# A change to a kernel

A Trainium2 kernel in raw Bass. Each change is traced through the code before it is run; then its result is given, and at the end why.

## The inputs

From the reference program:

~~~python
kernel_name = 'mk_xattn_ffn_d1_seqx_r4_6466b8'
~~~

The reference program's inputs, by name, type and shape:

~~~text
x: float32 [16, 128, 512]
ctx_2048: float32 [16, 128, 512]
L0_xattn_Wq: float32 [512, 512]
L0_xattn_Wk: float32 [128, 512]
L0_xattn_Wv: float32 [128, 512]
L0_xattn_Wfc: float32 [512, 512]
L0_xattn_bfc: float32 [512]
L0_ffn_w_gating: float32 [2, 512, 2048]
L0_ffn_w_linear: float32 [2048, 512]
~~~

## The kernel

This version passes the check below. Parts that the changes do not touch are left out, as marked.

~~~python
from contextlib import ExitStack
import concourse.bass as bass
from concourse import mybir
F32 = mybir.dt.float32
F32R = mybir.dt.float32r
F16 = mybir.dt.float16
BF16 = mybir.dt.bfloat16
FP8 = mybir.dt.float8e4
ALU = mybir.AluOpType
ACT = mybir.ActivationFunctionType
AX_X = mybir.AxisListType.X
AX_XY = mybir.AxisListType.XY
P = 128
D = 512
KT = D // P
BATCHES = 16
SEQ = 128
NB = 2
TOK = NB * SEQ
NP = BATCHES // NB
RING = 4 * NB
HEADS, GROUPS, HD = 32, 8, 16
HPG = HEADS // GROUPS
PAIRS = GROUPS // 2
HIDDEN = 2048
HT = HIDDEN // P
EPS = 1e-5
FP8_MAX = 240.0
QUARTER = HD ** -0.5
TILES = NB * GROUPS
LAG = 3
PBUF = LAG + 1
P32BUF = 3
VPARTS = 3
VW = VPARTS * HD + 1
UHEADS = 2 * HPG
USES = HEADS // UHEADS
SUMS = NB * USES
CHUNK = 1024
MAX_ROWS = 2
SROWS = 96
SBANKS = 2 * HPG
UH = 2
UNITS = HT // UH
W_KV, W_Q, W_FC, W_GATE, W_LIN = 0, 1, 3, 5, 5 + HT
CHUNKS = W_LIN + HT // 2
STAGES = 3
W_PLACE = ["q0", "q1", "q2", "st0", "st1", "st2", "x4", "x6", "l0", "g0", "g1", "l1"]
W_FREE = len(W_PLACE)
W_PLACE += ["st0", "st1", "st2", "x6", "l0", "g0", "g1", "l1", "st0"]
W_PLACE += ["x6", "st1", "st2", "st0", "st1", "st2", "st0", "st1"]
W_DVE = [7, 8, 9, 10, 15, 16, 17, 18, 19, 20, 27, 28]
W_AHEAD = 2
W_CLAMPED = [c for c in range(W_GATE, CHUNKS) if c not in W_DVE]
CLAMP_SLOTS = ((9,), ())
CAST_SLOTS = ((3, 5, 11), ())
DVE_SLOTS = ((5, 6, 8, 10), (2, 4, 6, 8, 11, 13), (1, 3))
CLAMPS_UP = ((0, 1, 2), tuple(range(6)))
W_LOADS = ((range(W_FREE, 17), (), (), range(17, 21)), (range(21, 24), (24,), (25, 26), (27, 28)))
W_PARTS = (1, 1, 1, 1, 1)
WARM = 28
BUSY = dict(max=12, first=2, xn=5, xT=6, early=1, max2=8, unit=2, row=8)
SLOTS = TILES + LAG + 1
S_MAX = 3
S_K = {True: (0, 1), False: (0, 1)}
S_V = {True: (1, 2), False: (2, 3)}
S_X = {True: (3, 4), False: (5, 6)}
S_Q = {True: tuple(range(5, 13)), False: tuple(range(8, 16))}
M_UNIT = {True: 1, False: 5}
S_EARLY = {True: {n: 1 for n in range(13, 20)}, False: {15: 1, 16: 1, 17: 1, 18: 2}}
M_EARLY = {True: {n: 1 for n in range(14, 20)}, False: {16: 1, 17: 1, 18: 1}}
EARLY_BANK = ("G1", "T0", "T1")
BIAS_UNIT = (0, 0)
S_NORM = 0
CTX_UNIT = (0, 1, UNITS - 3)
CHAIN_E = dict(turn=0, project=(4, 5, 6, 7), residual=8, rstd=8, norm=9, turn2=13)
CHAIN_0 = dict(turn=-2, project=(-2,) * KT, residual=1, rstd=1, norm=2, turn2=7)
CHAIN_OUT = dict(turn=12, project=(14, 15, 16, 17), residual=-2, rstd=-2, norm=-2, turn2=-2)
CHAIN_LAST = dict(turn=13, project=(15, 16, 17, 18), residual=20, rstd=19, norm=-2, turn2=-1)
def down_slots(p):
    return [(0, NB * (p - 2)), (GROUPS + 1, NB * (p - 2) + 1)] if p >= 2 else []
def chain_in_e(b):
    return b % NB == 1 and b < BATCHES - 1
def score_range(p, k):
    return range(SBANKS - 1 + k, SBANKS + k + (k == UNITS - 1)) if p == 0 else range(2 * k, 2 * k + 2)
def up_chain(p):
    return NB * p + (p == NP - 1)
def chains(p):
    got = ([(CHAIN_OUT, 0)] if p == 0 else []) + ([(CHAIN_0, 0)] if p == 1 else []) + ([(CHAIN_E, NB * p - 1)] if p else [])
    return got + ([(CHAIN_LAST, BATCHES - 2)] if p == NP - 1 else [])
def early_bank(q, i, s):
    return EARLY_BANK[s] if q >= 2 and i == 0 and s < len(EARLY_BANK) else None
# ... lines 93 to 115 left out
BANK_AT, BANK_USER = bank_sequence()
def xattn_ffn_kernel(nc, x_d, ctx_d, w_d, bfc_d, out_d):
    ctx = ExitStack()
    with ctx:
        def sb(name, shape, dt):
            return ctx.enter_context(nc.sbuf_tensor(name, shape, dt))
        def sem(name):
            return ctx.enter_context(nc.semaphore(name))
# ... lines 124 to 128 left out
        with nc.sbuf_tensor("raw_l", [P, 2, CHUNK], F32) as raw_l:
            pass
        wlin8 = sb("wlin8", [P, HT, D], FP8)
# ... lines 132 to 139 left out
        xr = sb("xr", [P, RING, D], F32)
# ... lines 141 to 145 left out
        with nc.sbuf_tensor("act8_last", [P, HT, NB, SEQ], FP8) as act8_last:
            pass
        kmask = sb("kmask", [P, PAIRS, 2, TOK], F32R)
        with nc.sbuf_tensor("raw", [P, PAIRS, CHUNK], F32) as raw:
# ... lines 150 to 166 left out
        with nc.sbuf_tensor("raw_g", [P, 2, CHUNK], F32) as raw_g:
# ... lines 168 to 170 left out
        prod = sb("prod", [P, 2, UH * TOK], BF16)
        act8 = sb("act8", [P, HT, NB, SEQ], FP8)
        bn1 = sb("bn1", [P, NB, 6], F32)
        mv1 = sb("mv1", [P, NB, 2], F32)
# ... lines 175 to 180 left out
        bank = [ctx.enter_context(nc.psum_tensor(f"bank{i}", [P, D], F32)) for i in range(8)]
        A, T, O, G = bank[0:2], bank[2:4], bank[4:6], bank[6:8]
        bank_named = {f"{name}{n}": pair[n] for name, pair in (("A", A), ("T", T), ("O", O), ("G", G)) for n in range(2)}
        up_bank = [(G[0], G[1]), (O[0], O[1])]
        x_in = [sem(f"x_in{r}") for r in range(RING)]
        c_in = sem("c_in")
        w_in = {name: sem(f"w_in_{name}") for name in dict.fromkeys(W_PLACE)}
# ... lines 188 to 190 left out
        m_stacked = [sem(f"m_stacked{i}") for i in range(NB)]
        stored = [sem(f"stored{r}") for r in range(RING)]
        parity_ok, filled, consts, sel_in, zeroed, ident8_ok = (
            sem("parity_ok"), sem("filled"), sem("consts"), sem("sel_in"), sem("zeroed"), sem("ident8_ok"))
# ... lines 195 to 213 left out
        gate_done, ff_done, ff_ok, gelu_ok, prod_ok, act_ok = (
            sem("gate_done"), sem("ff_done"), sem("ff_ok"), sem("gelu_ok"), sem("prod_ok"), sem("act_ok"))
        lin_done, out_ok = sem("lin_done"), sem("out_ok")
        def tok(i):
            return slice(i * SEQ, (i + 1) * SEQ)
        def act_tile(r):
            return act8_last if r == NP - 1 else act8
        def chunk_place(c):
            name = W_PLACE[c]
            if name[0] == "s":
                return stage[:, int(name[2]), :]
            if name[0] in "qlg":
                return {"q": raw, "l": raw_l, "g": raw_g}[name[0]][:, int(name[1]), :]
            r = int(name[1])
            return xr[:, r:r + 2, :].rearrange("p b n -> p (b n)")
        def chunk_fp8(c):
            if c < W_LIN:
                return wgate8[:, c - W_GATE, :, :, :].rearrange("p k a n -> p (k a n)")
            h = 2 * (c - W_LIN)
            return wlin8[:, h:h + 2, :].rearrange("p h n -> p (h n)")
        def chunk_in(c):
            return w_in[W_PLACE[c]], 16 * W_PLACE[:c + 1].count(W_PLACE[c])
        def chunk_free(c):
            if c < W_GATE:
                return w_lo[c], W_PARTS[c]
            return (w_cast, W_CLAMPED.index(c) + 1) if c in W_CLAMPED else (w_conv, W_DVE.index(c) + 1)
        def last_of(name):
            return max(c for c in range(CHUNKS) if W_PLACE[c] == name)
# ... lines 242 to 254 left out
        def bank_of(*key):
            if key[0] == "S" and early_bank(*key[1:]):
                return bank_named[early_bank(*key[1:])]
            return bank_named[BANK_AT[key]]
        def m_bank(q, i):
            return T[1] if q and i == 0 else bank_of("M", q, i)
        def early_done(q, name):
            return TILES * q + EARLY_BANK.index(name) + 1
        def project_source(q, part):
            if q == 0:
                return ks[:, 1, :, :, :].rearrange("p (u h) a n -> p u (h a) n", u=2)[:, part, :, :]
            return cx[:, part, :, :]
        def chain_banks(b):
            if b == 0:
                return (G[0], G[0], G[0])
            if b == BATCHES - 2:
                return (A[0], A[1], A[0])
            return (G[1], G[1], G[1]) if chain_in_e(b) else (T[0], T[1], T[0])
        def lin_bank(b):
            if b >= BATCHES - 2 * NB:
                return A[b % 2]
            return G[0]
        def root2(b):
            return chain_banks(b)[1][:, NB:NB + 1]
        block = ctx.enter_context(nc.Block())
        @block.sync
        def _(sp):
            def load_chunk(c):
                before = [e for e in range(c) if W_PLACE[e] == W_PLACE[c]]
                if before:
                    sp.wait_ge(*chunk_free(before[-1]))
                sp.dma_start(chunk_place(c), w_d[c]).then_inc(chunk_in(c)[0], 16)
            def load_x(q):
                for b in (NB * q, NB * q + 1):
                    r = b % RING
                    if b >= RING:
                        sp.wait_ge(stored[r], 16 * (b // RING))
                    elif f"x{r - r % 2}" in W_PLACE:
                        sp.wait_ge(*chunk_free(last_of(f"x{r - r % 2}")))
                    sp.dma_start(xr[:, r, :], x_d[b]).then_inc(x_in[r], 16)
            def load_ctx(q):
                if q:
                    sp.wait_ge(c_lo, 2 * q)
                sp.dma_start(cin[:, :, :], ctx_d[q]).then_inc(c_in, 16)
            def mask_k(q):
                sp.wait_ge(k_hi, 2 * (q + 1))
                sp.wait_ge(s_done, TILES * q)
                for hp in range(PAIRS):
                    rows = slice(32 * hp, 32 * hp + 32)
                    sp.dma_start(kmask[rows, hp, :, :].bitcast(F32), khl[rows, 0, :, :].bitcast(F32)).then_inc(k_masked, 16)
            def stack_k(q, hp):
                if hp == 0:
                    sp.wait_ge(k_lo, 2 * (q + 1))
                    if q >= 2:
                        sp.wait_ge(st_done, TILES * (q - 1))
                for slot, part in enumerate((0, 0, 1)):
                    sp.dma_start(ks[32 * slot:32 * slot + 32, q % 2, hp, :, :].bitcast(F32),
                                 khl[32 * hp:32 * hp + 32, part, :, :].bitcast(F32)).then_inc(k_stacked, 16)
            def stack_q(q, hp):
                if hp == (0 if q else PAIRS // 2):
                    sp.wait_ge(q_lo, 2 * (q + 1))
                    if q:
                        sp.wait_ge(st_done, TILES * q)
                    else:
                        for c in range(W_KV, W_FC):
                            sp.wait_ge(*chunk_free(c))
                if q == 0:
                    sp.wait_ge(wk_lo, 1)
                for slot, part in enumerate((0, 1, 0)):
                    sp.dma_start(qs[32 * slot:32 * slot + 32, hp, :, :].bitcast(F32),
                                 cq[32 * hp:32 * hp + 32, part, :, :].bitcast(F32)).then_inc(q_stacked[hp], 16)
            def stack_max(q, i):
                sp.wait_ge(mrow_ok, NB * q + i + 1)
                n = PAIRS * HPG
                sp.dma_start(qs[SROWS:SROWS + MAX_ROWS, :, :, tok(i)].rearrange("r a j k -> r (a j) k").bitcast(F32),
                             mrow[0:MAX_ROWS * n, i, :].bitcast(F32)).then_inc(m_stacked[i], 16)
            def store(b):
                sp.wait_ge(out_ok, b + 1)
                sp.dma_start(out_d[b], xr[:, b % RING, :]).then_inc(stored[b % RING], 16)
            load_ctx(0)
            load_chunk(W_KV)
            load_x(0)
            for c in range(W_Q, W_FC):
                load_chunk(c)
            sp.dma_start(bias[:, :], bfc_d.partition_broadcast(P)).then_inc(b_in, 16)
            for c in range(W_FC, W_GATE):
                load_chunk(c)
# ... lines 342 to 349 left out
            for hp in range(PAIRS):
                sp.wait_ge(q_stacked[hp], 16 * 3)
            for c in range(W_GATE + W_AHEAD, W_FREE):
                if c == W_GATE + W_AHEAD + STAGES:
                    stack_max(0, 1)
                load_chunk(c)
            for p in range(NP):
                q = p + 1
                downs = down_slots(p)
                if p:
                    stack_max(p, 1)
                if q < NP:
                    mask_k(q)
                    for c in W_LOADS[p][0] if p < 2 else ():
                        load_chunk(c)
                    if p == 0:
                        load_ctx(q + 1)
                        load_x(q + 1)
                    for hp in range(PAIRS):
                        stack_k(q, hp)
                    if p and q + 1 < NP:
                        load_ctx(q + 1)
                    for c in W_LOADS[p][1] if p < 2 else ():
                        load_chunk(c)
                for at, b in downs[:1]:
                    store(b)
                if q < NP:
                    for hp in range(PAIRS):
                        stack_q(q, hp)
                for at, b in downs[1:]:
                    store(b)
                if p and q + 1 < NP:
                    load_x(q + 1)
                for c in W_LOADS[p][2] if p < 2 else ():
                    load_chunk(c)
                if p and q < NP:
                    stack_max(q, 0)
                if p == 0:
                    sp.wait_ge(m_stacked[0], 32)
                for c in W_LOADS[p][3] if p < 2 else ():
                    load_chunk(c)
            for b in range(BATCHES - 2 * NB, BATCHES):
                store(b)
            for r in range(RING):
                sp.wait_ge(stored[r], 16 * (BATCHES // RING))
        @block.tensor
        def _(pe):
            def three(out, a, b, first, last):
                pe.matmul(out, a[1], b[0], start=first, stop=False)
                pe.matmul(out, a[0], b[1], start=False, stop=False)
                return pe.matmul(out, a[0], b[0], start=False, stop=last)
            def take_bank(*key):
                if BANK_USER[key]:
                    pe.wait_ge(*bank_free(BANK_USER[key]))
            def warm_up():
                pe.wait_ge(consts, 1)
                for _ in range(WARM):
                    pe.transpose(O[1][:, 0:P], ident[:, :], ident[:, :])
            def keep_busy(out, n):
                for _ in range(n):
                    pe.transpose(out[:, 0:P], ident[:, :], ident[:, :])
            def project_k(q, lo, hi):
                if lo == 0:
                    if q == 0:
                        pe.wait_ge(wk_lo, 1)
                    pe.wait_ge(c_lo, 2 * (q + 1))
                    take_bank("K", q)
                for k in range(lo, hi):
                    mm = three(bank_of("K", q)[:, 0:TOK], [wk[:, p, k, :] for p in range(2)],
                               [cx[:, p, k, :] for p in range(2)], k == 0, k == KT - 1)
                if hi == KT:
                    mm.then_inc(k_done, 1)
            def project_v(q, b):
                if b == 0:
                    if q == 0:
                        pe.wait_ge(*chunk_free(W_KV))
                    take_bank("V", q)
                out = bank_of("V", q)[:, 2 * P * b:2 * P * b + 2 * P]
                for k in range(KT):
                    for part in (1, 0):
                        mm = pe.matmul(out, cx[:, part, k, tok(b)], wv[:, k, :, :].rearrange("p a n -> p (a n)"),
                                       start=k == 0 and part == 1, stop=k == KT - 1 and part == 0)
                if b == NB - 1:
                    mm.then_inc(v_done, 1)
            def turn_x(q, i):
                if q == 0 and i == 0:
                    pe.wait_ge(consts, 1)
                if q in (1, 2) and i == 0:
                    take_bank("X", q, i)
                    keep_busy(bank_of("X", q, i), BUSY["xn"])
                pe.wait_ge(xn_ok, NB * q + i + 1)
                take_bank("X", q, i)
                for k in range(KT):
                    mm = pe.transpose(bank_of("X", q, i)[:, k * P:(k + 1) * P], xn[:, i, k * P:(k + 1) * P], ident[:, :])
                mm.then_inc(xT_done, 1)
            def project_q(q, j, lo, hi):
                h = j // 2
# ... lines 447 to 454 left out
                for k in range(lo, hi):
                    if q == 0 and j == 0 and k % 2 == 0:
                        pe.wait_ge(*chunk_free(W_Q + k // 2))
                    mm = three(out, [wq[:, p, k, j * P:(j + 1) * P] for p in range(2)],
                               [project_source(q, p)[:, k, :] for p in range(2)], k == 0, k == KT - 1)
                if j % 2 and hi == KT:
                    mm.then_inc(q_done, 1)
            def scores(q, i, s):
                j, half = divmod(s, 2)
# ... lines 464 to 476 left out
            def turn_max(q, i):
                if q == 0 and i == 0:
                    take_bank("M", q, i)
                    keep_busy(m_bank(q, i), BUSY["max"])
                if q == 1 and i == 0:
                    keep_busy(G[1], BUSY["max2"])
                pe.wait_ge(max_ok, TILES * q + SBANKS * (i + 1))
                if i or q == 0:
                    take_bank("M", q, i)
                elif q >= 2:
                    pe.wait_ge(x1_ok, NB * (q - 1) + 1)
                pe.transpose(m_bank(q, i)[:, 0:P], mneg[:, i, :].bitcast(F32), ident[:, :]).then_inc(mT_done, 1)
            def scores_t(p, n):
# ... lines 490 to 500 left out
                elif p >= 2:
                    if n == 0:
                        pe.wait_ge(x2T_ok, NB * (p - 1) + 1)
                    else:
                        pe.wait_ge(x1_ok, NB * (p - 1) + 1)
                rows = slice(0, SROWS + MAX_ROWS)
                pe.matmul(T[n % 2][:, :], ks[rows, p % 2, g // 2, g % 2, tok(i)], qs[rows, g // 2, :, tok(i)],
                          start=True, stop=True).then_inc(st_done, 1)
            def weigh_values(p, n):
# ... lines 510 to 513 left out
                if n % 2 == 0:
                    if m >= 2:
                        pe.wait_ge(ao_ok, SUMS * p + m - 1)
                    elif p >= 2:
                        pe.wait_ge(gelu_ok, UNITS * (p - 1))
                        pe.wait_ge(ff_ok, UNITS * (p - 1))
                    elif p:
                        pe.wait_ge(ao_ok, SUMS * p - 1 + m)
                pe.wait_ge(plo_ok, TILES * p + n + 1)
                for j in range(HPG):
                    c = (HPG * (n % 2) + j) * VW
                    out = O[m % 2][:, c:c + VW]
                    pe.matmul(out, plo[:, (TILES * p + n) % PBUF, j * SEQ:(j + 1) * SEQ], vt[:, p % 2, i, g, :],
                              start=True, stop=False)
                    mm = pe.matmul(out, phi[:, (TILES * p + n) % PBUF, j * SEQ:(j + 1) * SEQ], vt[:, p % 2, i, g, :],
                                   start=False, stop=True)
                mm.then_inc(pv_done, 1)
            def turn_out(b):
                p = b // NB
                if b == BATCHES - 2:
                    pe.wait_ge(mrow_ok, BATCHES)
                elif b and not chain_in_e(b):
                    pe.wait_ge(phi_ok, TILES * (p + 1) - 1)
                    if p + 1 < NP:
                        pe.wait_ge(max_ok, early_done(p + 1, "T0"))
                elif b >= NB:
                    pe.wait_ge(ff_ok, UNITS * p - 1)
                pe.wait_ge(ao_ok, USES * (b + 1))
                for k in range(KT):
                    mm = pe.transpose(chain_banks(b)[0][:, k * P:(k + 1) * P], ao[:, b % NB, k * P:(k + 1) * P], ident[:, :])
                mm.then_inc(aoT_done, 1)
            def project_out(b, lo, hi):
                if lo == 0:
                    if b == 0:
                        pe.wait_ge(*chunk_free(W_FC))
                        pe.wait_ge(*chunk_free(W_FC + 1))
                    if b == BATCHES - 2:
                        pe.wait_ge(mrow_ok, BATCHES)
                    elif b and not chain_in_e(b):
                        pe.wait_ge(phi_ok, TILES * (b // NB + 1))
# ... lines 554 to 558 left out
                for k in range(lo, hi):
                    mm = three(chain_banks(b)[1][:, :], [aoT[:, h, k, :] for h in range(2)],
                               [wfc[:, h, k, :] for h in range(2)], k == 0, k == KT - 1)
                if hi == KT:
                    mm.then_inc(fc_done, 1)
            def turn_x2(b):
                if b == 0:
                    pe.wait_ge(ident8_ok, 1)
                if b == 0 or chain_in_e(b):
                    pe.wait_ge(x1_ok, b + 1)
                pe.wait_ge(xn2_ok, b + 1)
                for k in range(KT):
                    mm = pe.matmul(chain_banks(b)[2][:, k * P:(k + 1) * P], xn2[:, k * P:(k + 1) * P], ident8[:, :],
                                   start=True, stop=True)
                mm.then_inc(x2T_done, 1)
            def up(r, v, part):
                u = UNITS * r + v
                out = up_bank[u % 2][part]
                if part == 0:
                    if r == 0:
                        for c in range(W_GATE + UH * v, W_GATE + UH * (v + 1)):
                            pe.wait_ge(*chunk_free(c))
                    if v == 0:
                        pe.wait_ge(x2T_ok, NB * (r + 1))
                if v >= 2 or r == NP - 1:
                    pe.wait_ge(ff_ok if part else gelu_ok, u - 1)
                elif v == 1:
                    pe.wait_ge(ao_ok, SUMS * (r + 2) - 1 + part)
                else:
                    if r and not part:
                        pe.wait_ge(out_ok, NB * r)
                    if part and r + 2 < NP:
                        pe.wait_ge(max_ok, early_done(r + 2, "G1"))
                pair = slice(NB * (r % 2), NB * (r % 2) + NB)
                for h in range(UH):
                    for kk in range(KT):
                        mm = pe.matmul(out[:, h * TOK:(h + 1) * TOK], wgate8[:, UH * v + h, kk, part, :], x2T[:, pair, kk, :],
                                       start=kk == 0, stop=kk == KT - 1)
                mm.then_inc(ff_done if part else gate_done, 1)
            def down(b, lo, hi):
                if lo == 0:
                    if b >= BATCHES - NB:
                        pe.wait_ge(out_ok, b - 1)
                    elif b >= BATCHES - 2 * NB:
                        pe.wait_ge(*((x1_ok if b % NB else x2T_ok), BATCHES - 1))
                    elif b % NB:
                        pe.wait_ge(out_ok, b)
                    else:
                        pe.wait_ge(gelu_ok, UNITS * (b // NB + 1) - 1)
                pe.wait_ge(act_ok, UNITS * (b // NB) + hi // UH)
                if b == 0:
                    for c in range(W_LIN + lo // 2, W_LIN + (hi + 1) // 2):
                        pe.wait_ge(*chunk_free(c))
                for h in range(lo, hi):
                    mm = pe.matmul(lin_bank(b)[:, :], act_tile(b // NB)[:, h, b % NB, :], wlin8[:, h, :], start=h == 0, stop=h == HT - 1)
                if hi == HT:
                    mm.then_inc(lin_done, 1)
            def prepare(q, n):
                for half in range(2):
                    if n == S_K[q == 1][half]:
                        project_k(q, 2 * half, 2 * half + 2)
                for b in range(NB):
                    if n == S_V[q == 1][b]:
                        project_v(q, b)
                for i in range(NB):
                    if n == S_X[q == 1][i]:
                        turn_x(q, i)
                for j in range(HPG):
                    for half in range(2):
                        if n == S_Q[q == 1][2 * j + half]:
                            project_q(q, j, 2 * half, 2 * half + 2)
            warm_up()
            project_k(0, 0, KT)
            project_v(0, 0)
            for i in range(NB):
                turn_x(0, i)
            project_v(0, 1)
            for j in range(HPG):
                project_q(0, j, 0, KT)
                if j == 2:
                    for s in range(4):
                        scores(0, 0, s)
            for s in range(4, SBANKS):
                scores(0, 0, s)
            turn_max(0, 0)
            pe.wait_ge(q_lo, 2)
            for s in range(SBANKS):
                scores(0, 1, s)
                if s >= SBANKS // 2:
                    keep_busy(T[1], BUSY["first"])
            for p in range(NP):
# ... lines 650 to 679 left out
                            scores(q, 0, s)
                        early += S_EARLY[first].get(n, 0)
                c_b = up_chain(p)
                per = TILES // UNITS
                for k in range(UNITS):
                    if p and k == last:
                        turn_out(c_b)
                    if last and k == 3:
                        turn_x2(BATCHES - 2)
                    if q < NP and k == M_UNIT[first]:
                        turn_max(q, 0)
                    if p:
                        up(p - 1, k, 0)
                    if last and k == 2:
                        project_out(c_b, 0, KT)
                    if not first and k == (5 if last else 4):
                        turn_x2(c_b)
                    for s in score_range(p, k):
                        if p and s % per == per // 2:
                            up(p - 1, k, 1)
                        if q < NP and s >= early:
                            scores(q, *divmod(s, SBANKS))
                            if first:
                                keep_busy(G[1], BUSY["unit"])
                    if p and q < NP and k == 1:
                        project_out(c_b, 0, KT)
                if first:
                    keep_busy(G[1], BUSY["row"])
            for k in range(UNITS):
                for part in range(2):
                    up(NP - 1, k, part)
                if k == 1:
                    down(BATCHES - 4, 0, HT)
            for b in range(BATCHES - 3, BATCHES):
                down(b, 0, HT)
        @block.scalar
        def _(act):
            def weight_hi(c, pairs):
                act.wait_ge(*chunk_in(c))
                for dst, src in pairs:
                    ins = act.copy(dst, src)
                ins.then_inc(w_hi, 1)
            def square_hi(c, w, h):
                weight_hi(c, [(w[:, 0, 2 * h:2 * h + 2, :], chunk_place(c).rearrange("p (k n) -> p k n", k=2))])
            def chunk_cast(c):
                act.wait_ge(w_clamp, W_CLAMPED.index(c) + 1)
                if c == W_LIN:
                    for name in ("l0", "l1"):
                        act.wait_ge(*chunk_free(last_of(name)))
                act.activation(chunk_fp8(c), chunk_place(c), ACT.Copy, saturate=False).then_inc(w_cast, 1)
            def context_hi(q, h):
                if h == 0:
                    act.wait_ge(c_in, 16 * (q + 1))
                    if q == 1:
                        act.wait_ge(v_done, 1)
                    elif q:
                        act.wait_ge(q_done, 2 * q)
                act.copy(cx[:, 0, 2 * h:2 * h + 2, :], cin[:, 2 * h:2 * h + 2, :]).then_inc(c_hi, 1)
            def keys_hi(q):
                if q == 0:
                    act.wait_ge(parity_ok, 1)
                act.wait_ge(k_done, q + 1)
                if q:
                    act.wait_ge(k_stacked, 16 * 3 * PAIRS * q)
                if q >= 2:
                    act.wait_ge(k_masked, 16 * PAIRS * (q - 1))
                for a in range(2):
                    act.activation(khl[:, 0, a, :], bank_of("K", q)[:, 0:TOK], ACT.Identity,
                                   scale=parity[:, a:a + 1]).then_inc(k_hi, 1)
            def values_half(q):
                act.wait_ge(v_done, q + 1)
                act.copy(vhalf[:, :, :], bank_of("V", q)[:, :].rearrange("p (b a n) -> p b a n", b=NB, a=2)[:, :, 1, :]).then_inc(v_half, 1)
            def values_hi(q):
                act.wait_ge(v_sum, q + 1)
                act.copy(vt[:, q % 2, :, :, 0:HD], vsum[:, :, :].rearrange("p b (g d) -> p b g d", g=GROUPS)).then_inc(v_hi, 1)
            def values_mid(q):
                act.wait_ge(v_rest, q + 1)
                act.copy(vt[:, q % 2, :, :, HD:2 * HD],
                         vrest[:, :, :].rearrange("p b (g d) -> p b g d", g=GROUPS)).then_inc(v_mid, 1)
            def xT_high(q, i):
                act.wait_ge(xT_done, NB * q + i + 1)
                act.copy(project_source(q, 0)[:, :, tok(i)], bank_of("X", q, i)[:, :].rearrange("p (k n) -> p k n", k=KT)).then_inc(xT_hi, 1)
            def queries_hi(q, h):
                if q and h == 0:
                    for hp in range(PAIRS):
                        act.wait_ge(q_stacked[hp], 16 * 3 * q)
                act.wait_ge(q_done, 2 * q + h + 1)
                act.copy(cq[:, 0, 2 * h:2 * h + 2, :],
                         bank_of("Q", q, h)[:, :].rearrange("p (j n) -> p j n", j=2)).then_inc(q_hi, 1)
            def max_rows(q, i):
                act.wait_ge(mT_done, NB * q + i + 1)
                if q:
                    act.wait_ge(m_stacked[i], 16 * q)
                act.copy(mrow[:, i, :], m_bank(q, i)[0:32, 0:P]).then_inc(mrow_ok, 1)
            def weights(p, n):
                e = TILES * p + n
                act.wait_ge(st_done, e + 1)
                if e >= P32BUF:
                    act.wait_ge(plo_ok, e - P32BUF + 1)
                act.activation(p32[:, e % P32BUF, :], T[n % 2][:, :], ACT.Exp, scale=QUARTER).then_inc(p32_ok, 1)
                if e >= PBUF:
                    act.wait_ge(pv_done, e - PBUF + 1)
                act.activation(phi[:, e % PBUF, :], T[n % 2][:, :], ACT.Exp, scale=QUARTER).then_inc(phi_ok, 1)
            def out_hi(b):
                act.wait_ge(aoT_done, b + 1)
                if b:
                    act.wait_ge(fc_done, b)
                act.copy(aoT[:, 0, :, :], chain_banks(b)[0][:, :].rearrange("p (k n) -> p k n", k=KT)).then_inc(aoT_hi, 1)
            def x2_out(b):
                act.wait_ge(x2T_done, b + 1)
                if b >= 2 * NB:
                    act.wait_ge(ff_done, UNITS * (b // NB - 1))
                act.activation(x2T[:, b % (2 * NB), :, :], chain_banks(b)[2][:, :].rearrange("p (k n) -> p k n", k=KT), ACT.Copy,
                               saturate=False).then_inc(x2T_ok, 1)
            def gate_out(u):
                act.wait_ge(gate_done, u + 1)
                if u == 0:
                    for name in ("g0", "g1"):
                        act.wait_ge(*chunk_free(last_of(name)))
                if u >= 2:
                    act.wait_ge(prod_ok, u - 1)
                act.activation(gate[:, u % 2, :], up_bank[u % 2][0][:, :], ACT.Gelu_apprx_tanh).then_inc(gelu_ok, 1)
            def ff_out(u):
                act.wait_ge(ff_done, u + 1)
                act.copy(ff[:, u % 2, :], up_bank[u % 2][1][:, :]).then_inc(ff_ok, 1)
            def gelu_table():
                act.activation(spare[:, :], parity[:, 0:1], ACT.Gelu_apprx_tanh)
            def exp_table():
                act.activation(spare[:, :], parity[:, 0:1], ACT.Exp)
            def select_rows(b):
                if b == 0:
                    act.wait_ge(consts, 1)
                sel = max_sel[SROWS:P, :, 0:1].rearrange("p (o a) n -> p o a n", o=1)
                act.copy(ks[SROWS:P, b, :, :, :], sel.broadcast_to([P - SROWS, PAIRS, 2, TOK])).then_inc(sel_in, 1)
            def identity_fp8():
                act.activation(ident8[:, :], ident[:, :], ACT.Copy, saturate=False).then_inc(ident8_ok, 1)
            def mask_first():
                act.wait_ge(zeroed, 1)
                act.wait_ge(k_hi, 2)
                for hp in range(PAIRS):
                    rows = slice(32 * hp, 32 * hp + 32)
                    ins = act.copy(kmask[rows, hp, :, :], khl[rows, 0, :, :].bitcast(F32))
                ins.then_inc(k_masked_first, 1)
            def stack_max_first(q):
                n = MAX_ROWS * PAIRS * HPG
                act.wait_ge(mrow_ok, NB * q + 1)
                act.dma_start(qs[SROWS:SROWS + MAX_ROWS, :, :, tok(0)].rearrange("r a j k -> r (a j) k").bitcast(F32),
                              mrow[0:n, 0, :].bitcast(F32)).then_inc(m_stacked[0], 16)
            def stack_first(hp):
                if hp == 0:
                    act.wait_ge(q_lo, 2)
                    act.wait_ge(wk_lo, 1)
                    for c in range(W_KV, W_FC):
                        act.wait_ge(*chunk_free(c))
                for slot, part in enumerate((0, 1, 0)):
                    act.dma_start(qs[32 * slot:32 * slot + 32, hp, :, :].bitcast(F32),
                                  cq[32 * hp:32 * hp + 32, part, :, :].bitcast(F32)).then_inc(q_stacked[hp], 16)
            half = KT * P
            act.wait_ge(parity_ok, 1)
            exp_table()
            select_rows(0)
            identity_fp8()
# ... lines 842 to 865 left out
            for p in range(NP):
# ... lines 867 to 881 left out
                            x2_out(b)
                    if q < NP:
                        if n == S_K[first][1]:
                            keys_hi(q)
                        if n == S_V[first][1]:
                            values_half(q)
                        if n == S_V[first][1] + 1:
                            values_hi(q)
                        for i in range(NB):
                            if n == S_X[first][i]:
                                xT_high(q, i)
                        if n == S_V[first][1] + 3:
                            values_mid(q)
                        for h in range(2):
                            if n == S_Q[first][4 * h + 3]:
                                queries_hi(q, h)
                    if p and n == TILES - 1:
                        gelu_table()
                c_b = up_chain(p)
                for k in range(UNITS):
                    u = UNITS * (p - 1) + k
                    if p and k == last:
                        out_hi(c_b)
                    if last and k == 3:
                        x2_out(BATCHES - 2)
                    if q < NP and k == M_UNIT[first]:
                        max_rows(q, 0)
                        if first:
                            stack_max_first(q)
                    if p:
                        gate_out(u)
                    if not first and k == (5 if last else 4):
                        x2_out(c_b)
                    if p and q < NP and k == UNITS - 1:
                        exp_table()
                    if p:
                        ff_out(u)
                    if p < 2 and k - 1 in CLAMPS_UP[p]:
                        chunk_cast(clamped.pop(0))
                    if q + 1 < NP and 0 <= k - CTX_UNIT[min(p, 2)] < 2:
                        context_hi(q + 1, k - CTX_UNIT[min(p, 2)])
            for u in range(UNITS * (NP - 1), UNITS * NP):
                gate_out(u)
                ff_out(u)
        @block.vector
        def _(dve):
            def low(dst, src, high):
                return dve.tensor_tensor(dst, src, high.bitcast(F32), ALU.subtract)
            def weight_lo(c, triples):
                dve.wait_ge(w_hi, c + 1)
                for dst, src, high in triples:
                    ins = low(dst, src, high)
                ins.then_inc(w_lo[c], 1)
            def square_lo(c, w, h):
                rows = slice(2 * h, 2 * h + 2)
                weight_lo(c, [(w[:, 1, rows, :], chunk_place(c).rearrange("p (k n) -> p k n", k=2), w[:, 0, rows, :])])
            def chunk(c):
                dve.wait_ge(*chunk_in(c))
                if c == W_LIN:
                    for name in ("l0", "l1"):
                        dve.wait_ge(*chunk_free(last_of(name)))
                dve.tensor_scalar(chunk_fp8(c), chunk_place(c), FP8_MAX, -FP8_MAX, ALU.min, ALU.max,
                                  saturate=False).then_inc(w_conv, 1)
            def norm_stats(q):
                for i in range(NB):
                    b = NB * q + i
                    dve.wait_ge(x_in[b % RING], 16 * (b // RING + 1))
                    dve.bn_stats(bn1[:, i, :], xr[:, b % RING, :]).then_inc(stat1, 1)
                for i in range(NB):
                    dve.wait_ge(stat1, NB * q + i + 1)
                    dve.bn_aggr(mv1[:, i, :], bn1[:, i, :]).then_inc(mv1_ok, 1)
                dve.wait_ge(mv1_ok, NB * (q + 1))
                dve.tensor_scalar(var1[:, :], mv1[:, :, 1], EPS, None, ALU.add).then_inc(var1_ok, 1)
            def norm_apply(q, i):
                dve.wait_ge(rstd1_ok, q + 1)
                if q:
                    dve.wait_ge(xT_done, NB * (q - 1) + i + 1)
                x0 = xr[:, (NB * q + i) % RING, :]
                if q == 0 or q > 2:
                    dve.tensor_scalar(xn[:, i, :], x0, mv1[:, i, 0:1], rstd1[:, i:i + 1],
# ... lines 962 to 970 left out
            def context_low(q, h):
                rows = slice(2 * h, 2 * h + 2)
                dve.wait_ge(c_hi, 2 * q + h + 1)
                low(cx[:, 1, rows, :], cin[:, rows, :], cx[:, 0, rows, :]).then_inc(c_lo, 1)
            def keys_lo(q):
                dve.wait_ge(k_hi, 2 * (q + 1))
                for a in range(2):
                    dve.scalar_tensor_tensor(khl[:, 1, a, :], bank_of("K", q)[:, 0:TOK], parity[:, a:a + 1],
                                             khl[:, 0, a, :].bitcast(F32), ALU.mult, ALU.subtract).then_inc(k_lo, 1)
            def values_sum(q):
                dve.wait_ge(v_half, q + 1)
                dve.tensor_tensor(vsum[:, :, :], bank_of("V", q)[:, :].rearrange("p (b a n) -> p b a n", b=NB, a=2)[:, :, 0, :],
                                  vhalf[:, :, :], ALU.add).then_inc(v_sum, 1)
            def xT_low(q, i):
                dve.wait_ge(xT_hi, NB * q + i + 1)
                low(project_source(q, 1)[:, :, tok(i)], bank_of("X", q, i)[:, :].rearrange("p (k n) -> p k n", k=KT),
                    project_source(q, 0)[:, :, tok(i)]).then_inc(xT_lo, 1)
            def queries_lo(q, h):
                dve.wait_ge(q_hi, 2 * q + h + 1)
                rows = slice(2 * h, 2 * h + 2)
                low(cq[:, 1, rows, :], bank_of("Q", q, h)[:, :].rearrange("p (j n) -> p j n", j=2),
                    cq[:, 0, rows, :]).then_inc(q_lo, 1)
            def maxima(q, i, s):
                j, half = divmod(s, 2)
                dve.wait_ge(s_done, TILES * q + SBANKS * i + s + 1)
                if q and s == 0:
                    dve.wait_ge(mT_done, NB * (q - 1) + i + 1)
                dst = mneg[:, i, 0:HEADS].rearrange("p (a r j) -> p a r j", a=2, r=PAIRS)
                dve.tensor_reduce(dst[:, :, 2 * half:2 * half + 2, j].rearrange("p a r -> p r a"),
                                  bank_of("S", q, i, s)[:, :].rearrange("p (r a k) -> p r a k", r=2, a=2),
                                  AX_X, ALU.max, negate=True).then_inc(max_ok, 1)
            def orec(b):
                return O[b][:, UHEADS * VW:UHEADS * VW + UHEADS].rearrange("p (h o) -> p h o", o=1)
            def sums(p, m):
                b = m % 2
                o = O[b][:, 0:UHEADS * VW].rearrange("p (h c) -> p h c", h=UHEADS)
                dve.wait_ge(pv_done, TILES * p + 2 * m + 2)
                dve.reciprocal(orec(b), o[:, :, VW - 1:VW]).then_inc(orec_ok, 1)
                dve.wait_ge(orec_ok, SUMS * p + m + 1)
                dve.tensor_reduce(osum[:, b, :].rearrange("p (h d) -> p h d", h=UHEADS),
                                  o[:, :, 0:VPARTS * HD].rearrange("p h (a d) -> p h d a", a=VPARTS),
                                  AX_X, ALU.add).then_inc(osum_ok, 1)
            def divide(p, m):
                i, u = divmod(m, USES)
                b = m % 2
                if u == 0 and p:
                    dve.wait_ge(aoT_done, NB * (p - 1) + i + 1)
                dve.wait_ge(osum_ok, SUMS * p + m + 1)
                dve.tensor_tensor(ao[:, i, u * P:(u + 1) * P].rearrange("p (h d) -> p h d", h=UHEADS),
                                  osum[:, b, :].rearrange("p (h d) -> p h d", h=UHEADS),
                                  orec(b).broadcast_to([P, UHEADS, HD]),
                                  ALU.mult).then_inc(ao_ok, 1)
            def out_lo(b):
                dve.wait_ge(aoT_hi, b + 1)
                low(aoT[:, 1, :, :], chain_banks(b)[0][:, :].rearrange("p (k n) -> p k n", k=KT), aoT[:, 0, :, :]).then_inc(aoT_lo, 1)
            def residual(b):
                i = b % NB
                x1 = xr[:, b % RING, :]
                dve.wait_ge(xb_ok, b + 1)
                dve.wait_ge(fc_done, b + 1)
                dve.tensor_tensor(x1, x1, chain_banks(b)[1][:, :], ALU.add).then_inc(x1_ok, 1)
                dve.wait_ge(x1_ok, b + 1)
                dve.bn_stats(bn2[:, i, :], x1).then_inc(stat2, 1)
                dve.wait_ge(stat2, b + 1)
                dve.bn_aggr(mv2[:, i, :], bn2[:, i, :]).then_inc(mv2_ok, 1)
                dve.wait_ge(mv2_ok, b + 1)
                dve.tensor_scalar(var2[:, i:i + 1], mv2[:, i, 1:2], EPS, None, ALU.add).then_inc(var2_ok, 1)
            def norm2_apply(b):
                i = b % NB
# ... lines 1040 to 1042 left out
                if b >= NB:
                    dve.tensor_scalar(xn2[:, :], xr[:, b % RING, :], mv2[:, i, 0:1], rstd2[:, i:i + 1],
                                      ALU.subtract, ALU.mult, saturate=False).then_inc(xn2_ok, 1)
                else:
                    dve.tensor_copy(root2(b), rstd2[:, i:i + 1]).then_inc(root2_ok, 1)
                    dve.wait_ge(root2_ok, b + 1)
                    dve.scalar_tensor_tensor(xn2[:, :], xr[:, b % RING, :], mv2[:, i, 0:1], root2(b).broadcast_to([P, D]),
                                             ALU.subtract, ALU.mult, saturate=False).then_inc(xn2_ok, 1)
            def product(u):
                dve.wait_ge(gelu_ok, u + 1)
                dve.wait_ge(ff_ok, u + 1)
                dve.tensor_tensor(prod[:, u % 2, :], gate[:, u % 2, :], ff[:, u % 2, :], ALU.mult).then_inc(prod_ok, 1)
            def act_fp8(u):
                r, v = divmod(u, UNITS)
                if r == NP - 1:
                    if v == 0:
                        dve.wait_ge(s_done, TILES * NP)
                elif r and v == 0:
                    dve.wait_ge(lin_done, NB * r)
                dve.wait_ge(prod_ok, u + 1)
                dve.tensor_scalar(act_tile(r)[:, UH * v:UH * (v + 1), :, :].rearrange("p h b n -> p (h b n)"), prod[:, u % 2, :],
                                  FP8_MAX, -FP8_MAX, ALU.min, ALU.max, saturate=False).then_inc(act_ok, 1)
            def finish(b):
                x1 = xr[:, b % RING, :]
                dve.wait_ge(lin_done, b + 1)
                dve.tensor_tensor(x1, x1, lin_bank(b)[:, :], ALU.add).then_inc(out_ok, 1)
            half = KT * P
            kv = chunk_place(W_KV)[:, 0:half].rearrange("p (k n) -> p k n", k=KT)
            dve.wait_ge(consts, 1)
            dve.tensor_reduce(parity[:, :], ident[:, :].rearrange("p (k a d) -> p a k d", k=PAIRS, a=2),
                              AX_XY, ALU.add).then_inc(parity_ok, 1)
            for h in range(2):
                context_low(0, h)
# ... lines 1076 to 1095 left out
            for p in range(NP):
# ... lines 1097 to 1099 left out
                for n in range(SLOTS + 1):
# ... lines 1101 to 1135 left out
                    if p < len(DVE_SLOTS) and n in DVE_SLOTS[p]:
                        chunk(late.pop(0))
                u0, c_b = UNITS * (p - 1), up_chain(p)
                per = TILES // UNITS if q < NP else 0
                for k in range(UNITS):
                    if last and k == 1:
                        norm2_apply(BATCHES - 2)
                    if p and k == last:
                        out_lo(c_b)
                    if q < NP and k == 0:
                        for s in range(early, sum(S_EARLY[first].values())):
                            maxima(q, 0, s)
                        early = sum(S_EARLY[first].values())
                    if not first and k == 3:
                        norm2_apply(c_b)
                    for s in score_range(p, k) if per else ():
                        if p and s % per == per // 2 and k:
                            product(u0 + k - 1)
                            act_fp8(u0 + k - 1)
                        if s >= early:
                            maxima(q, *divmod(s, SBANKS))
                    if not per and k:
                        product(u0 + k - 1)
                        act_fp8(u0 + k - 1)
                    if not first and k == 1 + last:
                        residual(c_b)
                if p:
                    product(u0 + UNITS - 1)
                    act_fp8(u0 + UNITS - 1)
            for u in range(UNITS * (NP - 1), UNITS * NP):
                product(u)
                act_fp8(u)
                if u == UNITS * (NP - 1) + 2:
                    finish(BATCHES - 4)
            for b in range(BATCHES - 3, BATCHES):
                finish(b)
        @block.gpsimd
        def _(pool):
            def norm_rstd(q):
                pool.wait_ge(var1_ok, q + 1)
                pool.tensor_tensor(rstd1[:, :], var1[:, :], half_neg[:, :], ALU.pow).then_inc(rstd1_ok, 1)
            def norm2_rstd(b):
                i = b % NB
                pool.wait_ge(var2_ok, b + 1)
                pool.tensor_tensor(rstd2[:, i:i + 1], var2[:, i:i + 1], half_neg[:, 0:1], ALU.pow).then_inc(rstd2_ok, 1)
            def context_lo(q, h):
                rows = slice(2 * h, 2 * h + 2)
                pool.wait_ge(c_hi, 2 * q + h + 1)
                pool.tensor_tensor(cx[:, 1, rows, :], cin[:, rows, :], cx[:, 0, rows, :].bitcast(F32), ALU.subtract).then_inc(c_lo, 1)
            def values_rest(q):
                pool.wait_ge(v_hi, q + 1)
                pool.tensor_tensor(vrest[:, :, :].rearrange("p b (g d) -> p b g d", g=GROUPS),
                                   vsum[:, :, :].rearrange("p b (g d) -> p b g d", g=GROUPS),
                                   vt[:, q % 2, :, :, 0:HD], ALU.subtract).then_inc(v_rest, 1)
            def values_low(q):
                pool.wait_ge(v_mid, q + 1)
                pool.tensor_tensor(vt[:, q % 2, :, :, 2 * HD:3 * HD], vrest[:, :, :].rearrange("p b (g d) -> p b g d", g=GROUPS),
                                   vt[:, q % 2, :, :, HD:2 * HD], ALU.subtract).then_inc(v_ok, 1)
            def weights_lo(p, n):
                e = TILES * p + n
                pool.wait_ge(phi_ok, e + 1)
                pool.tensor_tensor(plo[:, e % PBUF, :], p32[:, e % P32BUF, :], phi[:, e % PBUF, :],
                                   ALU.subtract).then_inc(plo_ok, 1)
            def add_bias(q, i):
                x1 = xr[:, (NB * q + i) % RING, :]
                if q == 0 and i == 0:
                    pool.wait_ge(b_in, 16)
                pool.wait_ge(xn_ok, NB * q + i + 1)
                pool.tensor_tensor(x1, x1, bias[:, :], ALU.add).then_inc(xb_ok, 1)
            def weight_low(c, dst, src, high):
                pool.wait_ge(w_hi, c + 1)
                pool.tensor_tensor(dst, src, high.bitcast(F32), ALU.subtract).then_inc(w_lo[c], 1)
            def square_low(c, w, h):
                rows = slice(2 * h, 2 * h + 2)
                weight_low(c, w[:, 1, rows, :], chunk_place(c).rearrange("p (k n) -> p k n", k=2), w[:, 0, rows, :])
            def chunk_clamp(c):
                pool.wait_ge(*chunk_in(c))
                pool.tensor_scalar(chunk_place(c), chunk_place(c), FP8_MAX, -FP8_MAX, ALU.min, ALU.max).then_inc(w_clamp, 1)
# ... lines 1214 to 1242 left out
            for p in range(NP):
                first, last, q = p == 0, p == NP - 1, p + 1
                for n in range(SLOTS):
# ... lines 1246 to 1256 left out
                    for chain, b in chains(p):
                        if n == chain["rstd"]:
                            norm2_rstd(b)
                for k in range(UNITS):
                    if not first and k == 1 + last:
                        norm2_rstd(up_chain(p))
# ... lines 1263 to 1269 left out
def kernel(**inputs):
# ... lines 1271 to 1273 left out
    def host(name):
        return np.asarray(inputs[name])
# ... lines 1276 to 1280 left out
    wfc = host("L0_xattn_Wfc").T.reshape(KT, P, D).transpose(1, 0, 2)
    gate = host("L0_ffn_w_gating").reshape(2, KT, P, HT, P).transpose(3, 2, 1, 0, 4)
    lin = host("L0_ffn_w_linear").reshape(HT // 2, 2, P, D).transpose(0, 2, 1, 3)
    w = np.concatenate([
        np.concatenate([wk.reshape(1, P, -1), wv.reshape(1, P, -1)], axis=2),
        wq.reshape(P, 2, CHUNK).transpose(1, 0, 2),
        wfc.reshape(P, 2, CHUNK).transpose(1, 0, 2),
        gate.reshape(HT, P, CHUNK),
        lin.reshape(HT // 2, P, CHUNK),
    ])
    arrays = {"x": x, "ctx": ctx, "w": w, "bfc": host("L0_xattn_bfc")}
    arrays = {f"in_{k}": np.ascontiguousarray(v) for k, v in arrays.items()}
    nc = bacc.Bacc("TRN2", target_bir_lowering=False, num_devices=1)
    args = [nc.dram_tensor(k, v.shape, mybir.dt.from_np(v.dtype), kind="ExternalInput").ap() for k, v in arrays.items()]
    out = nc.dram_tensor("out", (BATCHES, SEQ, D), F32, kind="ExternalOutput").ap()
# ... lines 1296 to 1299 left out
~~~

## The check

Each version is built for the chip and then run in the instruction-level simulator with its race detector on. The run must end, and the outputs must be finite and agree with the reference within bounds. A version can fail by a data race, a semaphore race, a deadlock, NaN or inf, wrong values, a read of memory that it has not written, or a refusal by the build. The simulator fills memory that was never written with NaN and refuses most reads of bytes that still belong to an earlier tile. The race detector takes semaphore waits and drains, with what follows from them, as order. Queue order serves between TensorE's matmuls and transposes, except in the row-tile case below; on another engine it does not order a compute instruction's write after an earlier compute instruction's read, whatever the distance. It also counts as data races, when nothing orders them, two engines on one PSUM bank and 32-partition quadrant, reads included; two matmuls from different row tiles of one tiling mode into one bank and quadrant; and two Pool instructions in which different Q7 cores both read or both write the same 16 partitions, the cores being counted from each operand's start partition. A wait on an engine's compute instruction covers its earlier compute instructions. Most reads of SBUF or PSUM bytes last written under another tensor's name are refused, padding included.

## Change 1, to the kernel above

~~~diff
--- before.py
+++ after.py
@@ -388,10 +388,15 @@
                     sp.wait_ge(m_stacked[0], 32)
                 for c in W_LOADS[p][3] if p < 2 else ():
                     load_chunk(c)
-            for b in range(BATCHES - 2 * NB, BATCHES):
+            for b in range(BATCHES - 2 * NB, BATCHES - 1):
                 store(b)
+            b = BATCHES - 1
+            for c in range(2):
+                cols = slice(c * (D // 2), (c + 1) * (D // 2))
+                sp.wait_ge(out_ok, b + 1 + c)
+                sp.dma_start(out_d[b][:, cols], xr[:, b % RING, cols]).then_inc(stored[b % RING], 16)
             for r in range(RING):
-                sp.wait_ge(stored[r], 16 * (BATCHES // RING))
+                sp.wait_ge(stored[r], 16 * (BATCHES // RING + (r == b % RING)))
         @block.tensor
         def _(pe):
             def three(out, a, b, first, last):
@@ -613,6 +618,13 @@
                     mm = pe.matmul(lin_bank(b)[:, :], act_tile(b // NB)[:, h, b % NB, :], wlin8[:, h, :], start=h == 0, stop=h == HT - 1)
                 if hi == HT:
                     mm.then_inc(lin_done, 1)
+            def down_half(b, c):
+                cols = slice(c * (D // 2), (c + 1) * (D // 2))
+                pe.wait_ge(out_ok, b - 1)
+                for h in range(HT):
+                    mm = pe.matmul((A[1], G[0])[c][:, cols], act_tile(b // NB)[:, h, b % NB, :], wlin8[:, h, cols],
+                                   start=h == 0, stop=h == HT - 1)
+                mm.then_inc(lin_done, 1)
             def prepare(q, n):
                 for half in range(2):
                     if n == S_K[q == 1][half]:
@@ -710,8 +722,10 @@
                     up(NP - 1, k, part)
                 if k == 1:
                     down(BATCHES - 4, 0, HT)
-            for b in range(BATCHES - 3, BATCHES):
+            for b in range(BATCHES - 3, BATCHES - 1):
                 down(b, 0, HT)
+            for c in range(2):
+                down_half(BATCHES - 1, c)
         @block.scalar
         def _(act):
             def weight_hi(c, pairs):
@@ -912,7 +926,7 @@
                         gate_out(u)
                     if not first and k == (5 if last else 4):
                         x2_out(c_b)
-                    if p and q < NP and k == UNITS - 1:
+                    if q == NP - 1 and k == UNITS - 1:
                         exp_table()
                     if p:
                         ff_out(u)
@@ -920,6 +934,8 @@
                         chunk_cast(clamped.pop(0))
                     if q + 1 < NP and 0 <= k - CTX_UNIT[min(p, 2)] < 2:
                         context_hi(q + 1, k - CTX_UNIT[min(p, 2)])
+                if p and q < NP - 1:
+                    exp_table()
             for u in range(UNITS * (NP - 1), UNITS * NP):
                 gate_out(u)
                 ff_out(u)
@@ -1167,8 +1183,14 @@
                 act_fp8(u)
                 if u == UNITS * (NP - 1) + 2:
                     finish(BATCHES - 4)
-            for b in range(BATCHES - 3, BATCHES):
+            for b in range(BATCHES - 3, BATCHES - 1):
                 finish(b)
+            for c in range(2):
+                cols = slice(c * (D // 2), (c + 1) * (D // 2))
+                b = BATCHES - 1
+                x1 = xr[:, b % RING, cols]
+                dve.wait_ge(lin_done, b + 1 + c)
+                dve.tensor_tensor(x1, x1, (A[1], G[0])[c][:, cols], ALU.add).then_inc(out_ok, 1)
         @block.gpsimd
         def _(pool):
             def norm_rstd(q):
~~~

### Trace

**Step 1. The hunks, in order.**
- Sync: batches 12..14 keep `store(b)`. Batch 15 becomes two DMAs of 256 columns of `xr[:, 7]`, waiting `out_ok` 16 and 17. The final wait on `stored[7]` becomes 48.
- Tensor: new `down_half(b, c)`, writing `A[1][:, 0:256]` and `G[0][:, 256:512]`, incrementing `lin_done` each time.
- Tensor tail: `down` runs for 13 and 14, then `down_half(15, 0)` and `down_half(15, 1)`.
- Scalar: `exp_table()` at k == 7 is kept only for q == 7. For p = 1..5 it moves behind the unit loop.
- Vector: `finish` runs for 13 and 14, then two half adds wait `lin_done` 16 and 17 and increment `out_ok`.

**Step 2. Semaphore counts of the tail.** `lin_done` gains one per batch. `down(12)` gives 13, `down(13)` 14, `down(14)` 15, and the halves 16 and 17. Vector waits `dve.wait_ge(lin_done, b + 1 + c)`, that is 16 and 17, so each half add waits for its own matmul group. `out_ok` gains one per `finish`: 12 gives 13, 13 gives 14, 14 gives 15, and the halves 16 and 17. Sync waits 16 and 17. All increments of either semaphore come from one engine in a row, so no other increment can meet these waits.

**Step 3. Can the tail hang?** PE waits `out_ok` 14 in `down_half`. That is `finish(13)`, which needs `lin_done` 14 from `down(13)`, earlier on PE. `down(14)` waits `out_ok` 13, that is `finish(12)`. Vector issues it inside the unit loop, at u == 58. It needs `lin_done` 13 from `down(12)`, issued after `up(7, 1, ...)`. Nothing waits for a later item of its own queue.

**Step 4. Is `A[1]` free for half 0?** `lin_bank(13)` is `A[1]`, read by `finish(13)`. `pe.wait_ge(out_ok, b - 1)` with b = 15 is 14, exactly that read. `finish(14)` reads `A[0]`, another bank. Earlier users of `A[1]`, among them the chain of batch 14, lie behind `down(13)`'s own wait `x1_ok` 15 and its write.

**Step 5. Is `G[0]` free for half 1?** `down_half` has no wait that names the gate path. The last user of `G[0]` is `up(7, 6, 0)`: u = 56 + 6 = 62 is even, so `up_bank[0][0]` is `G[0]`, and ACT's `gate_out(62)` reads it. Could PE overwrite it before that read? `down(14, 0, HT)` precedes on PE and waits `act_ok`, 8 * 7 + 16 // 2 = 64. That increment is `act_fp8(63)`, behind `product(63)`, which waits `gelu_ok` 64 and `ff_ok` 64. `gate_out(63)` follows `gate_out(62)` on ACT, and a wait covers earlier instructions. ACT has therefore finished with `G[0]`. Vector's last `lin_bank` read there was `finish(11)`, long before, since batches 12 and up use A; the later `up` writes already passed it.

**Step 6. Operands of the halves.** The old `down(15)` also waited `act_ok` 64, and `down_half` drops it. `act_tile(7)` is `act8_last`, written by `act_fp8(56)` to `act_fp8(63)`. The wait of 64 in `down(14)` stands on the same queue before both halves, so all 16 h slices are written. `wlin8` was waited for in `down(0)`. The moving operand is 256 fp8 columns, the stationary 128, and the output 256 fp32 in one bank, all starting at partition 0.

**Step 7. Accumulation bits.** The Trainium skill's PSUM page says that the first matmul of a group clears the bits of the whole 2 KiB bank on the written quadrants. Would half 1 spoil half 0? They use different banks, and half 0's group is closed before half 1 starts. Each h == 0 uses `start=True` over exactly the columns later read, so no stale sum enters. `lin_done` rides on h == 15, and a vector read of columns 0:256 of `A[1]` touches nothing unwritten.

**Step 8. Bank conflict between the halves.** Vector reads `A[1]` for half 0 while PE may write `G[0]` for half 1. The bank differs, so the rule on bank and quadrant is not met. Vector's half 1 read waits 17, by which time PE has nothing left. Using two banks is what makes the overlap legal.

**Step 9. `xr` slot 7.** The half adds read and write columns 0:256, then 256:512. The last vector accesses of `xr[:, 7]` before them are `residual(15)` and `norm2_apply(15)`, the latter partly left out. The printed chain is: `xn2_ok` to `turn_x2(15)`, to `x2T_ok` 16, to `up(7, 0, 0)`, to gates, `act_ok` and then `lin_done` 16. That orders both the read and the write. The first DMA reads bytes 0..1023 of the slot while vector may write bytes 1024..2047, so the ranges are disjoint. Each DMA waits for its own add.

**Step 10. The stores' semaphore.** The DMA page warns that two DMAs in flight on one semaphore can fill an intermediate count. `stored[7]` receives 16 from batch 7 and 32 from batch 15. The intermediate 16 is waited for only in `load_x(7)`, earlier on SP than the batch 15 stores, when only batch 7 has incremented. The final wait is 16 * (2 + 1) = 48, the full total. For other rings it is 32, and b is still 15 in that expression. Shapes agree: `out_d[15][:, cols]` and `xr[:, 7, cols]` are both 128 by 256 fp32.

**Step 11. The moved `exp_table`.** For p = 1..5 the call now follows `ff_out` and `context_hi`; for p = 6 it stays; at p = 7 and p = 0 there is none, as before. It reads `parity`, written once by vector and waited for at the start, and writes `spare`, which no printed line reads. Could its write clash with the next `gelu_table`? Between them ACT runs `weights` with waits on `plo_ok`. Pool produces that after later ACT `phi_ok` increments, and these cover the call. The values of `ff_out`, a copy, do not depend on the table: the ScalarE page lists copy in every set. The move carries no wait or increment, so no count shifts.

**Step 12. Names and unseen lines.** `cols`, `c`, `b` and `x1` are locals of their block functions, and the helper functions take or set their own. `bank_free`, `bank_sequence` and `scores` are partly left out, but the tail uses no `bank_of`.

**Step 13. Weighing.** No fault was found. The riskiest new access is `down_half(15, 1)` writing `G[0]` with no wait of its own on the gate read. It is closed by `pe.wait_ge(act_ok, UNITS * (b // NB) + hi // UH)` in `down(14)`, value 64. The forecast is that the version passes.

Verdict before the run: it passes the check (chance of passing: 93 in 100).

### Result

The version passed the check.

## Why change 1 passed

A near version failed with a data race:

~~~text
PsumBankConflict: PSUM bank conflict (core 0): DVE READ(bank1) and the earlier PE WRITE(bank1) both use PSUM bank 1, partitions 0-31, and nothing orders them: the earlier instruction is PE instruction #3689 and engine DVE is only synchronized with PE instructions through #3673.
Prior Instruction I-5197 :  PE Matmult out=[dt.float32@bank1_set+256:[[512, 128], [1, 256]]] in=[dt.float8e4@wlin8_set+7936:[[8192, 128], [1, 256]], dt.float8e4@act8_last_set+3968:[[4096, 128], [1, 128]]] start_tensor_calc=False stop_tensor_calc=True tile_size=(128, 128) tile_position=(0, 0)  update:S[lin_done]++1
[cut]
~~~

From that version to this one:

~~~diff
--- before.py
+++ after.py
@@ -623,5 +623,5 @@
                 pe.wait_ge(out_ok, b - 1)
                 for h in range(HT):
-                    mm = pe.matmul(lin_bank(b)[:, cols], act_tile(b // NB)[:, h, b % NB, :], wlin8[:, h, cols],
+                    mm = pe.matmul((A[1], G[0])[c][:, cols], act_tile(b // NB)[:, h, b % NB, :], wlin8[:, h, cols],
                                    start=h == 0, stop=h == HT - 1)
                 mm.then_inc(lin_done, 1)
@@ -927,5 +927,5 @@
                     if not first and k == (5 if last else 4):
                         x2_out(c_b)
-                    if p and q < NP and k == UNITS - 1:
+                    if q == NP - 1 and k == UNITS - 1:
                         exp_table()
                     if p:
@@ -935,4 +935,6 @@
                     if q + 1 < NP and 0 <= k - CTX_UNIT[min(p, 2)] < 2:
                         context_hi(q + 1, k - CTX_UNIT[min(p, 2)])
+                if p and q < NP - 1:
+                    exp_table()
             for u in range(UNITS * (NP - 1), UNITS * NP):
                 gate_out(u)
@@ -1189,5 +1191,5 @@
                 x1 = xr[:, b % RING, cols]
                 dve.wait_ge(lin_done, b + 1 + c)
-                dve.tensor_tensor(x1, x1, lin_bank(b)[:, cols], ALU.add).then_inc(out_ok, 1)
+                dve.tensor_tensor(x1, x1, (A[1], G[0])[c][:, cols], ALU.add).then_inc(out_ok, 1)
         @block.gpsimd
         def _(pool):
~~~

The easiest place to break is the overlap at the tail. Vector waits `lin_done` 16 and adds half 0 while TensorE may already run the 16 matmuls of half 1. No line makes half 1 wait for that read: `pe.wait_ge(out_ok, b - 1)` asks for 14, which is `finish(13)`. What keeps it legal is `(A[1], G[0])[c][:, cols]`, on both the matmul and the add, because disjoint columns do not help. The PSUM skill page and the check both count collisions by bank and 32-partition quadrant, not by address.

The near version used `lin_bank(b)` for both halves, and `lin_bank(15)` is `A[1]`, bank1. Its message names the PE write at `bank1_set+256` with `wlin8_set+7936` and `act8_last_set+3968`. Those offsets are 15 * 512 + 256 and 15 * 256 + 128, so it is the last matmul of half 1. Vector was synchronized through #3673, and 3689 - 3673 = 16, exactly one half. The DVE read is likely the half 0 add, since the printed message does not name its instruction.

Moving half 1 to `G[0]` adds a hazard against `gate_out(62)`. `down(14)` closes it: its `act_ok` wait of 64 lies behind `gelu_ok` 64.

The trace in hindsight. Step 8 decided it, stating that the two banks make the overlap legal; step 5 closed the new use of `G[0]` through `act_ok` 64. The recounts agree: `lin_done` and `out_ok` end at 17, `stored[7]` at 48, and the last user of `G[0]` is u = 62. The pass settles, for the checker, the partly unseen `norm2_apply` in step 9 and the moved `exp_table` in step 11, where the declaration of `spare` is not printed. Step 12 set `bank_of` aside for the tail on printed lines. Behaviour on a chip was not run.

To carry over. When a matmul output is split so that one half is read while the other is computed, check that the halves lie in different PSUM banks or 32-partition quadrants, since separate columns of one bank and quadrant still collide, and that the newly used bank's last reader is ordered before the write.
